# A change to a kernel

A Trainium2 kernel in Tile for eight cores. Each change is traced through the code before it is run; then its result is given, and at the end why.

## The inputs

From the reference program:

~~~python
kernel_name = 'mk_recurrent_d1_jaxref_r8_216fce'
_drawn_inputs = setup_float32
def setup_float32(seed: int=0):
    np.random.seed(seed)
    _w = jnp.asarray
    def _L0_attn_setup():
        import jax, jax.numpy as jnp
        import numpy as np
        B, T, C, H = (2, 256, 256, 16)
        HD = C // H
        BASE = 10000.0
        def _rope_tables(seq_len, d):
            p = jnp.arange(d // 2, dtype=jnp.float32)
            theta = jnp.power(BASE, -2.0 ** p / d)
            pos = jnp.arange(1, seq_len + 1, dtype=jnp.float32)[:, None]
            c = pos * theta
            ang = jnp.concatenate([c, c], axis=-1)
            return (jnp.cos(ang), jnp.sin(ang))
        def _rope(x):
            d = x.shape[-1]
            cos, sin = _rope_tables(x.shape[-2], d)
            half = d // 2
            x_rot = jnp.concatenate([-x[..., half:], x[..., :half]], axis=-1)
            return x * cos + x_rot * sin
        key = jax.random.key(0)
        k1, k2, k3 = jax.random.split(key, 3)
        x = jax.random.normal(k1, (B, T, C), dtype=jnp.float32)
        Wqkv = jax.random.normal(k2, (3 * C, C), dtype=jnp.float32) * 0.02
        bqkv = jnp.zeros((3 * C,), dtype=jnp.float32)
        Wo = jax.random.normal(k3, (C, C), dtype=jnp.float32) * 0.02
        bo = jnp.zeros((C,), dtype=jnp.float32)
        return {'x': x, 'Wqkv': Wqkv, 'bqkv': bqkv, 'Wo': Wo, 'bo': bo}
    _L0_attn_in = _L0_attn_setup()
    def _L0_ffn_setup():
        import math
        import jax, jax.numpy as jnp
        import numpy as np
        DIM = 256
        RANK = 8
        B, T = (4, 512)
        def _orthogonal(key, n):
            a = jax.random.normal(key, (n, n), dtype=jnp.float32)
            q, r = jnp.linalg.qr(a)
            q = q * jnp.sign(jnp.diagonal(r))[None, :]
            return q
        key = jax.random.key(0)
        kx, kf = jax.random.split(key)
        x = jax.random.normal(kx, (B, T, DIM), dtype=jnp.float32)
        fkeys = jax.random.split(kf, RANK)
        factors = jnp.stack([_orthogonal(fkeys[r], DIM) * (r + 1) ** (-0.5) for r in range(RANK)])
        bias = jnp.zeros((DIM,), dtype=jnp.float32)
        return {'x': x, 'factors': factors, 'bias': bias}
    _L0_ffn_in = _L0_ffn_setup()
    _d = {'L0_attn_x': _L0_attn_in['x'], 'L0_attn_Wqkv': _L0_attn_in['Wqkv'], 'L0_attn_bqkv': _L0_attn_in['bqkv'], 'L0_attn_Wo': _L0_attn_in['Wo'], 'L0_attn_bo': _L0_attn_in['bo'], 'L0_ffn_factors': _L0_ffn_in['factors'], 'L0_ffn_bias': _L0_ffn_in['bias']}
    _x0 = _d['L0_attn_x']
    _d['L0_attn_x'] = jax.random.normal(jax.random.fold_in(jax.random.key(0), 1), (4, 512, 256), dtype=_x0.dtype)
    del _x0
    return _d
def setup_float32(seed=0):
    import zlib
    import numpy as np
    out = dict(_drawn_inputs(seed))
    spreads = {'L0_attn_bqkv': (0.0, 0.754), 'L0_attn_bo': (0.0, 0.397), 'L0_ffn_bias': (0.0, 0.8)}
    factors = {'L0_attn_Wqkv': 8.0, 'L0_attn_Wo': 4.974}
    for name, (base, spread) in spreads.items():
        noise = np.random.default_rng([zlib.crc32(name.encode()), seed]).standard_normal(out[name].shape)
        drawn = base * np.exp(spread * noise) if base else spread * noise
        out[name] = jnp.asarray(drawn.astype(out[name].dtype))
    for name, factor in factors.items():
        out[name] = (out[name] * factor).astype(out[name].dtype)
    return out
def setup_inputs():
    return {k: jnp.asarray(v).astype(jnp.bfloat16) for k, v in setup_float32(0).items()}
~~~

## The kernel

This version passes the check below.

~~~python
import contextlib
import numpy as np
import ml_dtypes
import concourse.bass as bass
from concourse import mybir
from concourse.libnrt import PhysicalAddress, get_dma_mask_from_physical, logical_to_physical_core_id
F32 = mybir.dt.float32
BF = mybir.dt.bfloat16
F16 = mybir.dt.float16
AF = mybir.ActivationFunctionType
OP = mybir.AluOpType
AX = mybir.AxisListType
PSUM = bass.MemoryType.PSUM
POOL = mybir.EngineType.Pool
MROW = 22
def input_shard_spec():
    return {"L0_attn_x": (("core_a", "core_b"), None, None)}
def _consts():
    ident = np.eye(128)
    sel = np.zeros((128, 256))
    for h in range(8):
        base = (h // 4) * 128 + (h % 4) * 32
        for e in range(16):
            sel[h * 16 + e, base + e] = 1.0
        for d in range(8):
            sel[h * 16 + d + 8, base + 16 + d] = -1.0
            sel[h * 16 + d, base + 16 + d + 8] = 1.0
    for j in range(8):
        sel[:, 32 * j + MROW] = 0.0
    dup = np.zeros((128, 128))
    for a in range(128):
        for b in range(128):
            if a // 32 == b // 32 and a % 16 == b % 16 and a % 32 != MROW and b % 32 != MROW:
                dup[a, b] = 0.25
    neg = np.zeros((128, 4))
    neg[MROW::32, 2:] = -1.0
    p = np.arange(8, dtype=np.float32)
    theta = np.power(np.float32(10000.0), (-(np.float32(2.0) ** p) / np.float32(16))).astype(np.float32)
    pos = np.arange(1, 513, dtype=np.float32)[:, None]
    c = (pos * theta).astype(np.float32)
    ang = np.concatenate([c, c], axis=-1).astype(np.float64)
    tab = np.zeros((128, 512))
    for j in range(4):
        tab[32 * j:32 * j + 16] = np.cos(ang).T
        tab[32 * j + 16:32 * j + 32] = np.sin(ang).T
        tab[32 * j + MROW] = 1.0
    mains, masks, tabs = [], [], []
    def bands(row):
        mask = np.where(row[None, :] > row[:, None], -1.0e30, 0.0)
        m2 = np.tile(mask.reshape(4, 32, 128).transpose(1, 0, 2).reshape(32, 512), (4, 1))
        m1 = np.tile(mask.T.reshape(4, 32, 128).transpose(1, 0, 2).reshape(32, 512), (4, 1))
        return np.concatenate([m1, m2], axis=1)
    for par in range(2):
        row = np.concatenate([np.arange(par, 128, 2), np.arange(1 - par, 128, 2)])
        perm = np.zeros((128, 128))
        perm[row, np.arange(128)] = 1.0
        mains.append(np.concatenate([sel, perm, neg, ident, dup], axis=1))
        masks.append(bands(row))
        tb = tab.reshape(128, 4, 128).copy()
        tb[:, 1::2] = tb[:, 1::2][:, :, row]
        tabs.append(tb.reshape(128, 512))
    masks.append(bands(np.arange(128)))
    return np.stack(mains).astype(ml_dtypes.bfloat16), np.stack(masks).astype(ml_dtypes.bfloat16), np.stack(tabs).astype(np.float16)
def _peer(arm, r):
    base = arm.logical - arm.logical % 8
    phys = logical_to_physical_core_id(base + r, arm.node_id_4)
    here = int(arm) % 128
    return (PhysicalAddress.from_phys(phys, node_id=arm.node_id_4), get_dma_mask_from_physical(here, phys),
            bin(get_dma_mask_from_physical(phys, here)).count("1"))
def kernel(tc, ins, outs):
    nc = tc.nc
    x = ins["L0_attn_x"]
    wqkv, bqkv = ins["L0_attn_Wqkv"], ins["L0_attn_bqkv"]
    wo, bo = ins["L0_attn_Wo"], ins["L0_attn_bo"]
    fac, fb = ins["L0_ffn_factors"], ins["L0_ffn_bias"]
    out = outs[0]
    main_np, mask_np, tab_np = _consts()
    mask_d = nc.inline_tensor(mask_np, name="c_mask")
    main_d = nc.inline_tensor(main_np, name="c_main")
    tab_d = nc.inline_tensor(tab_np, name="c_tab")
    hp_g = nc.gpsimd.partition_id() % 2
    hp_s = nc.sync.partition_id() % 2
    hp_a = nc.scalar.partition_id() % 2
    with tc.tile_pool(name="sb", bufs=1) as sb, \
            tc.tile_pool(name="p1", bufs=2, space=PSUM) as pp1, \
            tc.tile_pool(name="p2", bufs=3, space=PSUM) as pp2, \
            tc.tile_pool(name="pym", bufs=1, space=PSUM) as pym:
        xr = sb.tile([128, 4, 256], BF, name="xr")
        cm = sb.tile([128, 644], BF, name="cm")
        mks = [sb.tile([128, 2, 4, 128], BF, name=f"mk{k}") for k in range(2)]
        wr = sb.tile([128, 3, 256], BF, name="wr")
        bcol = sb.tile([128, 4], BF, name="bcol")
        tab = sb.tile([128, 512], F16, name="tab")
        fr = sb.tile([128, 2, 8, 256], BF, name="fr")
        wor = sb.tile([128, 2, 2, 128], BF, name="wor")
        fbr = sb.tile([128, 256], BF, name="fbr")
        bor = sb.tile([128, 256], BF, name="bor")
        xq = sb.tile([128, 256], BF, name="xq")
        sel = cm[:, 0:256]
        perm = cm[:, 256:384]
        neg = cm[:, 384:388]
        ident = cm[:, 388:516]
        dup = cm[:, 516:644]
        ones = sb.tile([128, 128], BF, name="ones")
        half = sb.tile([128, 128], BF, name="half")
        mxp = [sb.tile([128, 2, 128], BF, name=f"mxp{t}") for t in range(4)]
        vt = sb.tile([128, 4, 8, 17], BF, name="vt")
        eps = sb.tile([128, 1], F32, name="eps")
        quarter = sb.tile([128, 128], BF, name="quarter")
        gat = {k: sb.tile([128, 8, 256], BF, name=f"gat{k}") for k in (1, 2, 0)}
        osum = {k: sb.tile([128, 4, 256], BF, name=f"osum{k}") for k in (2, 0)}
        yr = sb.tile([128, 2, 64], BF, name="yr")
        yt = sb.tile([128, 2, 2, 64], BF, name="yt")
        yf = {k: sb.tile([128, 128], BF, name=f"yf{k}") for k in (2, 0)}
        def wrow(s, cc):
            return wr[:, s, cc * 128:(cc + 1) * 128]
        wqk = sb.tile([128, 2, 2, 256], BF, name="wqk")
        wv = sb.tile([128, 2, 128], BF, name="wv")
        wot = sb.tile([128, 2, 256], BF, name="wot")
        bpos = sb.tile([128, 4], F32, name="bpos")
        xn = sb.tile([128, 4, 256], BF, name="xn")
        st = sb.tile([128, 4, 6], F32, name="st")
        mv = sb.tile([128, 4, 2], F32, name="mv")
        rs = sb.tile([128, 4], F32, name="rs")
        xnt = sb.tile([128, 2, 512], BF, name="xnt")
        xno = sb.tile([128, 2, 3, 128], BF, name="xno")
        qs = sb.tile([128, 2, 512], BF, name="qs")
        ks = sb.tile([128, 2, 512], BF, name="ks")
        qd = sb.tile([128, 2, 512], BF, name="qd")
        fsum = sb.tile([128, 2, 256], BF, name="fsum")
        th = sb.tile([128, 3, 256], F32, name="th")
        g2t = sb.tile([128, 3, 256], F32, name="g2t")
        xg = sb.tile([128, 256], F32, name="xg")
        zer = sb.tile([128, 512], BF, name="zer")
        ym = pym.tile([128, 512], F32, name="ym")
        qp2 = ym[:, 136:392]
        def fill(n_):
            for _ in range(n_):
                nc.tensor.matmul(ym[:], zer[:, 0:128], zer[:], start=True, stop=True)
        def fillq():
            nc.tensor.matmul(ym[:, 136:376], zer[:, 0:128], zer[:, 0:240], start=True, stop=True, skip_group_check=True)
        def fillw(ap, n_):
            for _ in range(n_):
                nc.tensor.matmul(ap, zer[:, 0:128], zer[:], start=True, stop=True, skip_group_check=True)
        def stat(t):
            nc.vector.bn_stats(st[:, t], xr[:, t])
        def aggr(t):
            nc.vector.bn_aggr(mv[:, t], st[:, t])
        def rstd(hf):
            hs = slice(2 * hf, 2 * hf + 2)
            nc.scalar.activation(rs[:, hs], mv[:, hs, 1], AF.Sqrt, bias=eps[:])
            nc.vector.reciprocal(rs[:, hs], rs[:, hs])
        def norm(t):
            nc.vector.tensor_scalar(xn[:, t], xr[:, t], mv[:, t, 0:1], rs[:, t:t + 1], OP.subtract, OP.mult)
        def xtr(hf):
            xp = pp2.tile([128, 2, 256], F32, tag="s2", name="xp")
            for t in range(2):
                for cc in range(2):
                    nc.tensor.matmul(xp[:, cc, t * 128:(t + 1) * 128], xn[:, 2 * hf + t, cc * 128:(cc + 1) * 128], perm if t else ident, start=True, stop=True)
            c = slice(256 * hf, 256 * hf + 256)
            nc.scalar.copy(xnt[:, :, c], xp[:])
        def wtr(s):
            pw = pp2.tile([128, 2, 256], F32, tag="s2", name="pw")
            for cc in range(2):
                nc.tensor.matmul(pw[:, cc], wrow(s, cc), sel, start=True, stop=True)
            nc.scalar.copy(wqk[:, s], pw[:])
        def proj(s, hf):
            c = slice(256 * hf, 256 * hf + 256)
            if hf == 0:
                pj = pp1.tile([128, 2, 512], F32, tag="s1", name="pj")
            else:
                pj = pp2.tile([128, 2, 256], F32, tag="s2", name="pj")
            pjs = [pj[:, g, 0:256] for g in range(2)]
            for g in range(2):
                for cc in range(2):
                    nc.tensor.matmul(pjs[g], wqk[:, s, cc, g * 128:(g + 1) * 128], xnt[:, cc, c],
                                     start=(cc == 0), stop=(cc == 1))
            return pjs
        def rope(s, hf, pjs):
            c = slice(256 * hf, 256 * hf + 256)
            dst = (qs, ks)[s]
            for g in range(2):
                nc.vector.scalar_tensor_tensor(dst[:, g, c], pjs[g], bpos[:, 2 * s + g:2 * s + g + 1], tab[:, c], OP.add, OP.mult)
        def rope1(s, pjs):
            dst = (qs, ks)[s]
            for g in range(2):
                qf = sb.tile([128, 256], F32, name=f"qf{s}{g}")
                nc.scalar.activation(qf[:], pjs[g], AF.Identity, bias=bpos[:, 2 * s + g:2 * s + g + 1])
                nc.gpsimd.tensor_tensor(dst[:, g, 256:512], qf[:], tab[:, 256:512], OP.mult)
        def double(hf, g):
            c = slice(256 * hf, 256 * hf + 256)
            qdp = pp2.tile([128, 256], F32, tag="s2", name="qdp")
            nc.tensor.matmul(qdp[:], dup, qs[:, g, c], start=True, stop=True)
            nc.scalar.copy(qd[:, g, c], qdp[:])
        def vproj(hf):
            vps = pp2.tile([128, 2, 128], F32, tag="s2", name="vps")
            for kl in range(2):
                kb = 2 * hf + kl
                for cc in range(2):
                    nc.tensor.matmul(vps[:, kl], xnt[:, cc, kb * 128:(kb + 1) * 128], wv[:, cc], start=(cc == 0), stop=(cc == 1))
            nc.scalar.copy(vt[:, 2 * hf:2 * hf + 2, :, 0:16], vps[:].rearrange("p k (h d) -> p k h d", h=8))
        def fadd():
            fa = sb.tile([128, 2, 4, 256], F32, name="fa")
            fb2 = sb.tile([128, 2, 2, 256], F32, name="fb2")
            nc.gpsimd.tensor_tensor(fa[:], fr[:, :, 0:4], fr[:, :, 4:8], OP.add)
            nc.gpsimd.tensor_tensor(fb2[:], fa[:, :, 0:2], fa[:, :, 2:4], OP.add)
            nc.gpsimd.tensor_tensor(fsum[:], fb2[:, :, 0], fb2[:, :, 1], OP.add)
        def gate0():
            sc = float(1.0 / np.sqrt(8.0))
            for cc in range(2):
                xv_ = xnt[:, cc].rearrange("p (h c q) -> p h c q", h=2, c=2)
                nc.gpsimd.tensor_scalar(xno[:, cc, 0].rearrange("p (h q) -> p h q", h=2), xv_[:, :, 1, 0:64], sc, None, OP.mult)
                nc.gpsimd.tensor_scalar(xno[:, cc, 1:3], xv_[:, :, 0], sc, None, OP.mult)
        def gate1(b0, nb):
            hps = pp2.tile([128, nb, 256], F32, tag="s2", name="hps")
            for k in range(nb):
                for cc in range(2):
                    nc.tensor.matmul(hps[:, k], xno[:, cc, b0 + k], fsum[:, cc], start=(cc == 0), stop=False)
                nc.tensor.matmul(hps[:, k], ones[:], fbr[:], start=False, stop=True)
            nc.scalar.activation(th[:, b0:b0 + nb], hps[:], AF.Tanh, scale=0.5)
            nc.vector.scalar_tensor_tensor(g2t[:, b0:b0 + nb], th[:, b0:b0 + nb], 1.0, hps[:], OP.add, OP.mult)
        def wotr():
            wps = pp2.tile([128, 2, 256], BF, tag="s2", name="wps")
            for cc in range(2):
                for rb in range(2):
                    nc.tensor.transpose(wps[:, cc, rb * 128:(rb + 1) * 128], wor[:, rb, cc], ident)
            nc.scalar.mul(wot[:], wps[:], 0.5)
        def gate2():
            cps = pp2.tile([128, 256], F32, tag="s2", name="cps")
            for cc in range(2):
                nc.tensor.matmul(cps[:], bcol[:, 2 + cc:3 + cc].to_broadcast([128, 128]), wot[:, cc], start=(cc == 0), stop=False)
            nc.tensor.matmul(cps[:], half[:], bor[:], start=False, stop=True)
            nc.vector.tensor_tensor(xg[:], g2t[:, 0], cps[:], OP.mult)
            nc.gpsimd.tensor_tensor(xg[:], xg[:], xq[:], OP.add)
        units = [(1, (0, 1)), (3, (0,)), (3, (1,)), (2, (0,)), (2, (1,)), (0, (0, 1))]
        n = len(units)
        pairs = [(i, p) for i in range(n) for p in range(2)]
        s1t, s2t, qd2, pts, ybs = {}, {}, {}, {}, {}
        ybase = {1: 0, 3: 376, 2: 0, 0: 376}
        def yvw(t):
            return ym[:, ybase[t]:ybase[t] + 136].rearrange("p (h d) -> p h d", h=8)
        def S1(m):
            i, p = pairs[m]
            t, gs = units[i]
            nk = 128 * (t + 1)
            ps = s1t[m] = pp1.tile([128, 2, 512], F32, tag="s1", name="s1")
            for gi, g in enumerate(gs):
                for j in (2 * p, 2 * p + 1):
                    r = slice(32 * j, 32 * j + 32)
                    nc.tensor.matmul(ps[:, j % 2, gi * nk:gi * nk + nk], qd[r, g, 128 * t:128 * t + 128], ks[r, g, 0:nk],
                                     start=(gi == 0), stop=True, skip_group_check=True)
        def band(dst, mk_, j, which, r):
            pr = slice(32 * j, 32 * j + 32)
            nc.tensor.matmul(dst[:, 32 * r:32 * r + 32], mk_[pr, which, r], ident[pr, 32 * j:32 * j + 32],
                             start=False, stop=True, skip_group_check=True)
        def M1(m):
            i, p = pairs[m]
            t, gs = units[i]
            for gi in range(len(gs)):
                c0 = 128 * (t + 1) * gi + 128 * t
                for r in range(4):
                    for jl in range(2):
                        band(s1t[m][:, jl, c0:c0 + 128], mks[1 - t % 2], 2 * p + jl, 0, r)
        def red(m):
            i, p = pairs[m]
            t, gs = units[i]
            nk, ng = 128 * (t + 1), len(gs)
            mo = mxp[t][:, gs[0]:gs[0] + ng].rearrange("p g (j e) -> p j g e", e=32)[:, 2 * p:2 * p + 2, :, MROW]
            nc.vector.tensor_reduce(mo, s1t[m][:, :, 0:ng * nk].rearrange("p j (g k) -> p j g k", g=ng), AX.X, OP.max)
        def qmax(i):
            t, gs = units[i]
            ng = len(gs)
            for gi, g in enumerate(gs):
                o_ = qp2[:, gi * 128:gi * 128 + 128]
                nc.tensor.matmul(o_, dup, qs[:, g, 128 * t:128 * t + 128], start=True, stop=False)
                nc.tensor.matmul(o_, mxp[t][:, g], ident, start=False, stop=True)
            qd2[i] = sb.tile([128, ng, 128], BF, name=f"qd2{i}")
            qo, qi = qd2[i][:].rearrange("p g q -> p (g q)"), qp2[:, 0:128 * ng]
            if i == 0:
                nc.vector.tensor_copy(qo, qi)
            else:
                nc.scalar.copy(qo, qi)
            pts[i] = sb.tile([128, 4, ng, 128 * (t + 1)], BF, name=f"pt{i}")
        def S2(m):
            i, p = pairs[m ^ 1]
            t, gs = units[i]
            nk = 128 * (t + 1)
            js = (2 * p, 2 * p + 1)
            for j in js:
                s2t[i, j] = pp2.tile([128, 512], F32, tag="s2", name="s2")
            for gi, g in enumerate(gs):
                for kb in range(t + 1):
                    for j in js:
                        r = slice(32 * j, 32 * j + 32)
                        c0 = gi * nk + 128 * kb
                        nc.tensor.matmul(s2t[i, j][:, c0:c0 + 128], ks[r, g, kb * 128:(kb + 1) * 128], qd2[i][r, gi, :],
                                         start=(gi == 0 and kb == 0), stop=True, skip_group_check=True)
        def M2(m):
            i, p = pairs[m ^ 1]
            t, gs = units[i]
            nk = 128 * (t + 1)
            for gi in range(len(gs)):
                c0 = gi * nk + 128 * t
                for r in range(4):
                    for j in (2 * p, 2 * p + 1):
                        band(s2t[i, j][:, c0:c0 + 128], mks[1 - t % 2], j, 1, r)
        def ex(m, jl):
            i, p = pairs[m ^ 1]
            t, gs = units[i]
            j = 2 * p + jl
            w = 128 * (t + 1) * len(gs)
            nc.scalar.activation(pts[i][:, j].rearrange("p g k -> p (g k)"), s2t[i, j][:, 0:w], AF.Exp)
        def pv(m):
            i, p = pairs[m ^ 1]
            t, gs = units[i]
            for j in (2 * p, 2 * p + 1):
                for gi, g in enumerate(gs):
                    for kb in range(t + 1):
                        nc.tensor.matmul(yvw(t)[:, 4 * g + j, :], pts[i][:, j, gi, kb * 128:(kb + 1) * 128], vt[:, kb, 4 * g + j, :],
                                         start=(kb == 0), stop=(kb == t), skip_group_check=True)
        def fin1a(t):
            yc = sb.tile([128, 8, 17], F32, name=f"yc{t}")
            nc.scalar.copy(yc[:], yvw(t))
            return yc
        def fin1n(t, yc):
            rl = sb.tile([128, 8], F32, name=f"rl{t}")
            nc.vector.reciprocal(rl[:], yc[:, :, 16])
            yb = ybs[t] = sb.tile([128, 8, 16], BF, name=f"yb{t}")
            nc.vector.tensor_tensor(yb[:], yc[:, :, 0:16], rl[:].unsqueeze(2).to_broadcast([128, 8, 16]), OP.mult)
        def fin1b(t):
            ytp = ym[:, 264:328].bitcast(BF)
            nc.tensor.transpose(ytp, ybs[t][:].rearrange("p h d -> p (h d)"), ident)
            if t % 2:
                nc.scalar.copy(yt[:, :, t // 2, :], ytp.rearrange("p (a b) -> p a b", a=2))
            else:
                nc.vector.tensor_copy(yf[t][:], ytp)
        def exch(cc_):
            for arm in tc.SwitchCoreId([POOL], n=128):
                me = arm.logical % 8
                to, dmask, n_in = _peer(arm, me ^ 1)
                cc_.remote_dma(yr[:], yt[:, 1], remote_sem=cc_.sems[3], pid=to.pnc, routing_id=to.rid, dma_engine_mask=dmask)
                cc_.wait_inc(cc_.sems[3], n_in, acquire=[yr[:]])
        def fin2o():
            sps = pp2.tile([128, 256], F32, tag="s2", name="sps")
            nc.tensor.matmul(sps[:], yt[:, 0].rearrange("p a b -> p (a b)"), wot[:, 0], start=True, stop=False)
            nc.tensor.matmul(sps[:], yr[:].rearrange("p a b -> p (a b)"), wot[:, 1], start=False, stop=True)
            tmp = sb.tile([128, 256], F32, name="tmp1")
            nc.vector.tensor_tensor(tmp[:], sps[:], g2t[:, 0], OP.mult)
            nc.vector.tensor_tensor(gat[1][:, 0, :], tmp[:], xg[:], OP.add)
        spss = {}
        def pre(t):
            sps = spss[t] = pp2.tile([128, 256], F32, tag="s2", name="sps")
            nc.tensor.matmul(sps[:], bcol[:, 2:3].to_broadcast([128, 128]), wot[:, 0], start=True, stop=False)
            nc.tensor.matmul(sps[:], quarter[:], bor[:], start=False, stop=False)
        def fin2e(t):
            nc.tensor.matmul(spss[t][:], yf[t][:], wot[:, 0], start=False, stop=True)
        def fin2v(t):
            sps = spss[t]
            tmp = sb.tile([128, 256], F32, name=f"tmp{t}")
            nc.vector.tensor_tensor(tmp[:], sps[:], g2t[:, 1 + t // 2], OP.mult)
            nc.vector.scalar_tensor_tensor(gat[t][:, 0, :], xr[:, t], 0.5, tmp[:], OP.mult, OP.add)
        def gather(k, cc_):
            for arm in tc.SwitchCoreId([POOL], n=128):
                me = arm.logical % 8
                to, dmask, _ = _peer(arm, 0)
                if me == 0:
                    cc_.wait_inc(cc_.sems[k], sum(_peer(arm, r)[2] for r in range(1, 8)), acquire=[gat[k][:]])
                else:
                    cc_.remote_dma(gat[k][:, me, :], gat[k][:, 0, :], remote_sem=cc_.sems[k], pid=to.pnc, routing_id=to.rid,
                                   dma_engine_mask=dmask)
        def store_o():
            ov = out.rearrange("b (h c2 q hh) c -> h c2 q b hh c", h=2, c2=2, hh=2)
            for h in range(2):
                nc.sync.dma_start(out=ov[h, 1], in_=gat[1][64 * h:64 * h + 64].rearrange("p (b hh) c -> p b hh c", hh=2))
        def store_e(t):
            gv = gat[t][:].rearrange("p (b two) c -> p b two c", two=2)
            ov = out.rearrange("b (t p) c -> t p b c", p=128)
            for h in range(2):
                b_ = slice(2 * h, 2 * h + 2)
                nc.vector.tensor_tensor(osum[t][:, b_], gv[:, b_, 0], gv[:, b_, 1], OP.add)
                nc.sync.dma_start(out=ov[t][:, b_], in_=osum[t][:, b_])
        ENG = mybir.EngineType
        es = contextlib.ExitStack()
        with es:
            es.enter_context(tc.manual_schedule(engines={ENG.PE, ENG.Activation, ENG.DVE, ENG.Pool}))
            xv = x.rearrange("one (t p) c -> p (one t) c", p=128)
            nc.sync.dma_start(out=xr[:, 0:2], in_=xv[:, 0:2])
            nc.sync.dma_start(out=xr[:, 2:4], in_=xv[:, 2:4])
            wv_ = wqkv.rearrange("(s two p) c -> p s two c", two=2, p=128)
            nc.sync.dma_start(out=wr[:], in_=wv_[:, :, bass.ds(hp_s, 1), :].rearrange("p s o c -> p s (o c)"))
            nc.scalar.preload_act_table(AF.Sqrt)
            mds = main_d[bass.ds(hp_s, 1), :, :].rearrange("o p c -> p (o c)")
            md = main_d[bass.ds(hp_a, 1), :, :].rearrange("o p c -> p (o c)")
            nc.scalar.dma_start(out=cm[:, 0:516], in_=md[:, 0:516])
            bv_ = bqkv.rearrange("(s two p) -> p s two", two=2, p=128)
            nc.scalar.dma_start(out=bcol[:, 0:3], in_=bv_[:, :, bass.ds(hp_a, 1)].rearrange("p s o -> p (s o)"), allow_slow_non_contiguous=True)
            nc.scalar.dma_start(out=tab[:], in_=tab_d[bass.ds(hp_a, 1), :, :].rearrange("o p c -> p (o c)"))
            nc.sync.dma_start(out=cm[:, 516:644], in_=mds[:, 516:644])
            nc.sync.dma_start(out=mks[0][:], in_=mask_d[bass.ds(hp_s, 1), :, :].rearrange("o p (a r k) -> p (o a) r k", a=2, r=4))
            fv = fac.rearrange("r (cc p) e -> p cc r e", p=128)
            for k in range(2):
                for cc in range(2):
                    nc.sync.dma_start(out=fr[:, cc, 4 * k:4 * k + 4], in_=fv[:, cc, 4 * k:4 * k + 4])
            for cc in range(2):
                wo_ = wo.rearrange("(r p) (two c) -> p r two c", p=128, two=2)[:, :, bass.ds(hp_s if cc == 0 else 1 - hp_s, 1), :]
                nc.sync.dma_start(out=wor[:, :, cc, :], in_=wo_.rearrange("p r o c -> p r (o c)"))
            nc.sync.dma_start(out=mks[1][:], in_=mask_d[2].rearrange("p (a r k) -> p a r k", a=2, r=4))
            nc.vector.memset(zer[:], 0.0)
            nc.vector.memset(eps[:], 1e-5)
            for t in (1, 3, 2, 0):
                nc.vector.memset(mxp[t][:], 0.0)
            nc.gpsimd.memset(vt[:, :, :, 16:17], 1.0)
            nc.gpsimd.memset(fbr[:], 0.0)
            nc.gpsimd.memset(bor[:], 0.0)
            nc.gpsimd.memset(ones[:], 1.0)
            nc.gpsimd.memset(half[:], 0.5)
            nc.gpsimd.memset(quarter[:], 0.25)
            for k in (1, 2, 0):
                nc.gpsimd.memset(gat[k][:].bitcast(F32), 0.0)
            cc_ = es.enter_context(tc.collective(
                replica_groups=[list(range(8))],
                shared_outs=[gt[:] for gt in gat.values()] + [yr[:]], sems=4))
            fill(8)
            stat(0)
            stat(1)
            aggr(0)
            aggr(1)
            nc.scalar.activation(rs[:, 0:2], mv[:, 0:2, 1], AF.Sqrt, bias=eps[:])
            stat(2)
            nc.vector.reciprocal(rs[:, 0:2], rs[:, 0:2])
            norm(0)
            norm(1)
            xp0 = pp2.tile([128, 2, 256], F32, tag="s2", name="xp")
            for t in range(2):
                for cc in range(2):
                    nc.tensor.matmul(xp0[:, cc, t * 128:(t + 1) * 128], xn[:, t, cc * 128:(cc + 1) * 128], perm if t else ident, start=True, stop=True)
            wtr(0)
            stat(3)
            aggr(2)
            aggr(3)
            nc.scalar.activation(rs[:, 2:4], mv[:, 2:4, 1], AF.Sqrt, bias=eps[:])
            nc.vector.tensor_copy(xnt[:, :, 0:256], xp0[:])
            nc.vector.reciprocal(rs[:, 2:4], rs[:, 2:4])
            nc.gpsimd.dma_start(out=bcol[:, 3:4], in_=bqkv.rearrange("(s two p) -> p s two", two=2, p=128)[:, 2, bass.ds(1 - hp_g, 1)],
                                allow_slow_non_contiguous=True)
            for h in range(2):
                nc.gpsimd.dma_start(
                    out=xq[64 * h:64 * h + 64],
                    in_=x.rearrange("one (h c2 q hh) c -> h q (one c2) hh c", h=2, c2=2, hh=2)[h][:, 1, bass.ds(hp_g, 1), :].rearrange("q o c -> q (o c)"))
            nc.gpsimd.dma_start(out=fbr[0:1, :], in_=fb[:].unsqueeze(0))
            nc.gpsimd.dma_start(out=bor[0:1, :], in_=bo[:].unsqueeze(0))
            norm(2)
            norm(3)
            bps = ym[:, 400:404]
            wtr(1)
            for s in range(2):
                for g in range(2):
                    nc.tensor.matmul(bps[:, 2 * s + g:2 * s + g + 1], sel[:, g * 128:(g + 1) * 128],
                                     bcol[:, s:s + 1], start=True, stop=True)
            nc.vector.tensor_tensor(bpos[:], bps, neg, OP.add)
            pj = proj(0, 0)
            rope(0, 0, pj)
            xtr(1)
            pj = proj(1, 0)
            pvw = pp2.tile([128, 2, 128], BF, tag="s2", name="pvw")
            for cc in range(2):
                nc.tensor.transpose(pvw[:, cc], wrow(2, cc), ident)
            double(0, 0)
            nc.scalar.copy(wv[:], pvw[:])
            pjb = proj(0, 1)
            double(0, 1)
            nc.scalar.preload_act_table(AF.Exp)
            rope(1, 0, pj)
            rope(0, 1, pjb)
            S1(0)
            M1(0)
            red(0)
            pj = proj(1, 1)
            rope1(1, pj)
            S1(1)
            M1(1)
            red(1)
            double(1, 0)
            double(1, 1)
            gate0()
            fadd()
            vproj(0)
            wotr()
            S1(2)
            M1(2)
            qmax(0)
            red(2)
            vproj(1)
            S1(3)
            M1(3)
            red(3)
            LA = 4
            ends = {1: 1, 5: 3, 9: 2, 11: 0}
            for m in range(12):
                i, p = pairs[m]
                if m == 0:
                    S2(m)
                    M2(m)
                    fillw(ym[:], 2)
                if m + LA < 12:
                    S1(m + LA)
                if m > 0:
                    S2(m)
                    M2(m)
                if m + LA < 12:
                    M1(m + LA)
                    red(m + LA)
                ex(m, 0)
                if m == 0:
                    fillw(ym[:], 2)
                elif m < 11:
                    fillq()
                if m > 0:
                    pv(m - 1)
                    if m - 1 in ends:
                        k = ends[m - 1]
                        fin1n(k, fin1a(k))
                ex(m, 1)
                if p == 0 and i + 1 < n:
                    qmax(i + 1)
                if m == 5:
                    gate1(0, 2)
                if m == 6:
                    gate2()
                if m == 8:
                    gate1(2, 1)
                if m - 2 in ends:
                    fin1b(ends[m - 2])
                    if m - 2 == 5:
                        exch(cc_)
                if m == 9:
                    fin2o()
                    gather(1, cc_)
                if m == 11:
                    pre(2)
                    fin2e(2)
                    pre(0)
            pv(11)
            fin1n(0, yvw(0))
            fin2v(2)
            gather(2, cc_)
            fin1b(0)
            fin2e(0)
            fin2v(0)
            gather(0, cc_)
            store_o()
            store_e(2)
            store_e(0)
~~~

## The check

Each version is built for the chip and then run in the instruction-level simulator with its race detector on. The run must end, and the outputs must be finite and agree with the reference within bounds. A version can fail by a data race, a semaphore race, a deadlock, NaN or inf, wrong values, a read of memory that it has not written, or a refusal by the build. The simulator fills memory that was never written with NaN and refuses most reads of bytes that still belong to an earlier tile. Tile gives a tile its slot at its first write; tiles of one tag take their slots in the order in which the code first writes them, while other ready work may be reordered; a deadlock over slots is found when the kernel is built.

## Change 1, to the kernel above

~~~diff
--- before.py
+++ after.py
@@ -12,6 +12,7 @@
 AX = mybir.AxisListType
 PSUM = bass.MemoryType.PSUM
 POOL = mybir.EngineType.Pool
+SC = float(1.0 / np.sqrt(8.0))
 MROW = 22
 def input_shard_spec():
     return {"L0_attn_x": (("core_a", "core_b"), None, None)}
@@ -101,7 +102,7 @@
         neg = cm[:, 384:388]
         ident = cm[:, 388:516]
         dup = cm[:, 516:644]
-        ones = sb.tile([128, 128], BF, name="ones")
+        rt8 = sb.tile([128, 128], BF, name="rt8")
         half = sb.tile([128, 128], BF, name="half")
         mxp = [sb.tile([128, 2, 128], BF, name=f"mxp{t}") for t in range(4)]
         vt = sb.tile([128, 4, 8, 17], BF, name="vt")
@@ -123,7 +124,6 @@
         mv = sb.tile([128, 4, 2], F32, name="mv")
         rs = sb.tile([128, 4], F32, name="rs")
         xnt = sb.tile([128, 2, 512], BF, name="xnt")
-        xno = sb.tile([128, 2, 3, 128], BF, name="xno")
         qs = sb.tile([128, 2, 512], BF, name="qs")
         ks = sb.tile([128, 2, 512], BF, name="ks")
         qd = sb.tile([128, 2, 512], BF, name="qd")
@@ -205,19 +205,16 @@
             nc.gpsimd.tensor_tensor(fa[:], fr[:, :, 0:4], fr[:, :, 4:8], OP.add)
             nc.gpsimd.tensor_tensor(fb2[:], fa[:, :, 0:2], fa[:, :, 2:4], OP.add)
             nc.gpsimd.tensor_tensor(fsum[:], fb2[:, :, 0], fb2[:, :, 1], OP.add)
-        def gate0():
-            sc = float(1.0 / np.sqrt(8.0))
-            for cc in range(2):
-                xv_ = xnt[:, cc].rearrange("p (h c q) -> p h c q", h=2, c=2)
-                nc.gpsimd.tensor_scalar(xno[:, cc, 0].rearrange("p (h q) -> p h q", h=2), xv_[:, :, 1, 0:64], sc, None, OP.mult)
-                nc.gpsimd.tensor_scalar(xno[:, cc, 1:3], xv_[:, :, 0], sc, None, OP.mult)
+        def rows(cc, k):
+            v = xnt[:, cc].rearrange("p (h c q) -> p h c q", h=2, c=2)
+            return v[:, :, 1, 0:64] if k == 0 else v[:, k - 1, 0, :]
         def gate1(b0, nb):
             hps = pp2.tile([128, nb, 256], F32, tag="s2", name="hps")
             for k in range(nb):
                 for cc in range(2):
-                    nc.tensor.matmul(hps[:, k], xno[:, cc, b0 + k], fsum[:, cc], start=(cc == 0), stop=False)
-                nc.tensor.matmul(hps[:, k], ones[:], fbr[:], start=False, stop=True)
-            nc.scalar.activation(th[:, b0:b0 + nb], hps[:], AF.Tanh, scale=0.5)
+                    nc.tensor.matmul(hps[:, k], rows(cc, b0 + k), fsum[:, cc], start=(cc == 0), stop=False)
+                nc.tensor.matmul(hps[:, k], rt8[:], fbr[:], start=False, stop=True)
+            nc.scalar.activation(th[:, b0:b0 + nb], hps[:], AF.Tanh, scale=0.5 * SC)
             nc.vector.scalar_tensor_tensor(g2t[:, b0:b0 + nb], th[:, b0:b0 + nb], 1.0, hps[:], OP.add, OP.mult)
         def wotr():
             wps = pp2.tile([128, 2, 256], BF, tag="s2", name="wps")
@@ -230,7 +227,7 @@
             for cc in range(2):
                 nc.tensor.matmul(cps[:], bcol[:, 2 + cc:3 + cc].to_broadcast([128, 128]), wot[:, cc], start=(cc == 0), stop=False)
             nc.tensor.matmul(cps[:], half[:], bor[:], start=False, stop=True)
-            nc.vector.tensor_tensor(xg[:], g2t[:, 0], cps[:], OP.mult)
+            nc.vector.scalar_tensor_tensor(xg[:], cps[:], SC, g2t[:, 0], OP.mult, OP.mult)
             nc.gpsimd.tensor_tensor(xg[:], xg[:], xq[:], OP.add)
         units = [(1, (0, 1)), (3, (0,)), (3, (1,)), (2, (0,)), (2, (1,)), (0, (0, 1))]
         n = len(units)
@@ -333,7 +330,7 @@
             if t % 2:
                 nc.scalar.copy(yt[:, :, t // 2, :], ytp.rearrange("p (a b) -> p a b", a=2))
             else:
-                nc.vector.tensor_copy(yf[t][:], ytp)
+                (nc.vector.tensor_copy if t else nc.scalar.copy)(yf[t][:], ytp)
         def exch(cc_):
             for arm in tc.SwitchCoreId([POOL], n=128):
                 me = arm.logical % 8
@@ -345,7 +342,7 @@
             nc.tensor.matmul(sps[:], yt[:, 0].rearrange("p a b -> p (a b)"), wot[:, 0], start=True, stop=False)
             nc.tensor.matmul(sps[:], yr[:].rearrange("p a b -> p (a b)"), wot[:, 1], start=False, stop=True)
             tmp = sb.tile([128, 256], F32, name="tmp1")
-            nc.vector.tensor_tensor(tmp[:], sps[:], g2t[:, 0], OP.mult)
+            nc.vector.scalar_tensor_tensor(tmp[:], sps[:], SC, g2t[:, 0], OP.mult, OP.mult)
             nc.vector.tensor_tensor(gat[1][:, 0, :], tmp[:], xg[:], OP.add)
         spss = {}
         def pre(t):
@@ -357,7 +354,7 @@
         def fin2v(t):
             sps = spss[t]
             tmp = sb.tile([128, 256], F32, name=f"tmp{t}")
-            nc.vector.tensor_tensor(tmp[:], sps[:], g2t[:, 1 + t // 2], OP.mult)
+            nc.vector.scalar_tensor_tensor(tmp[:], sps[:], SC, g2t[:, 1 + t // 2], OP.mult, OP.mult)
             nc.vector.scalar_tensor_tensor(gat[t][:, 0, :], xr[:, t], 0.5, tmp[:], OP.mult, OP.add)
         def gather(k, cc_):
             for arm in tc.SwitchCoreId([POOL], n=128):
@@ -412,7 +409,9 @@
             nc.gpsimd.memset(vt[:, :, :, 16:17], 1.0)
             nc.gpsimd.memset(fbr[:], 0.0)
             nc.gpsimd.memset(bor[:], 0.0)
-            nc.gpsimd.memset(ones[:], 1.0)
+            hi = float(ml_dtypes.bfloat16(1 / SC))
+            nc.gpsimd.memset(rt8[:], 1 / SC - hi)
+            nc.gpsimd.memset(rt8[0:32], hi)
             nc.gpsimd.memset(half[:], 0.5)
             nc.gpsimd.memset(quarter[:], 0.25)
             for k in (1, 2, 0):
@@ -447,7 +446,7 @@
                 nc.gpsimd.dma_start(
                     out=xq[64 * h:64 * h + 64],
                     in_=x.rearrange("one (h c2 q hh) c -> h q (one c2) hh c", h=2, c2=2, hh=2)[h][:, 1, bass.ds(hp_g, 1), :].rearrange("q o c -> q (o c)"))
-            nc.gpsimd.dma_start(out=fbr[0:1, :], in_=fb[:].unsqueeze(0))
+            nc.gpsimd.dma_start(out=fbr[0:33:32, :], in_=fb[:].unsqueeze(0).to_broadcast([2, 256]))
             nc.gpsimd.dma_start(out=bor[0:1, :], in_=bo[:].unsqueeze(0))
             norm(2)
             norm(3)
@@ -482,7 +481,6 @@
             red(1)
             double(1, 0)
             double(1, 1)
-            gate0()
             fadd()
             vproj(0)
             wotr()
@@ -513,8 +511,10 @@
                 ex(m, 0)
                 if m == 0:
                     fillw(ym[:], 2)
-                elif m < 11:
+                elif m < 12:
                     fillq()
+                    if m in (9, 11):
+                        fillq()
                 if m > 0:
                     pv(m - 1)
                     if m - 1 in ends:
~~~

### Trace

1. The diff, in order.
 - Module constant `SC = float(1.0 / np.sqrt(8.0))`, placed after the numpy import.
 - SBUF tile `ones` becomes `rt8`, same shape and dtype.
 - Tile `xno` [128,2,3,128] BF is removed.
 - `gate0` becomes `rows(cc, k)`, a view of `xnt`. `gate1` uses it as stationary operand, uses `rt8` for the bias row, and scales tanh by `0.5 * SC`.
 - `gate2`, `fin2o` and `fin2v` use `scalar_tensor_tensor` with `SC`.
 - `fin1b` copies for t=0 on ScalarE instead of VectorE.
 - Two memsets fill `rt8`.
 - The `fbr` DMA writes partitions 0 and 32 from a broadcast source.
 - The `gate0()` call goes away.
 - `fillq` also runs at m=11, and twice at m=9 and m=11, on `ym[:, 136:376]`.

2. Names. Does anything still read `ones`, `xno` or `gate0`? `ones` was read only in `gate1`, which now reads `rt8[:]`. `xno` was read only in `gate1`. The call to `gate0` is deleted. `SC` is global before `kernel` runs, and `hi` is assigned on the line before the memsets that use it. No name dangles, and SBUF use shrinks by 1536 bytes per partition.

3. Which columns does `rows` pick? `xnt[:, cc]` has 512 columns as h (step 256), c (step 128), q (step 1).
 - k=0: `v[:, :, 1, 0:64]` is columns 128..191 and 384..447, as the old `xv_[:, :, 1, 0:64]`.
 - k=1: `v[:, 0, 0, :]` is columns 0..127.
 - k=2: `v[:, 1, 0, :]` is columns 256..383. The old `xno[:, cc, 1:3]` held h=0 and h=1 of `xv_[:, :, 0]`, the same two.
 `gate1(0, 2)` uses k=0,1 and `gate1(2, 1)` uses k=2. The output rows keep their order.

4. Is the k=0 operand legal? Its shape is [128,2,64], steps 256 and 1, so it does not merge into one dim. The partitions come from dim 0 and step one row. The Trainium skill, on SBUF operands, describes an operand as a start address with step/count pairs in a 4-D layout, and reports measured TensorE stationary reads with a further step. So the hardware form exists: 2*64 = 128 columns against 128 output partitions. The printed matmuls flatten such operands (`yt[:, 0].rearrange("p a b -> p (a b)")`), but that one is contiguous. Whether the builder insists on two dims is not visible in the printed lines; this remains a residual risk.

5. Who writes `xnt` before `gate1`? Columns 0..255 come from `nc.vector.tensor_copy(xnt[:, :, 0:256], xp0[:])` and 256..511 from `xtr(1)`. Both precede the m loop, and `gate1(0, 2)` comes at m=5. Nothing writes `xnt` later, so losing the Pool copy loses no protection. The remaining cross-engine dependency on the tile is generated by Tile from the read itself.

6. Bias arithmetic. `1/SC` = 2.828427. Near it bf16 steps by 1/64, so `hi` = 181/64 = 2.828125 and the rest is about 0.000302. `rt8[:]` gets the rest on all partitions, then `rt8[0:32]` gets `hi`. `fbr` is zero except rows 0 and 32, which hold `fb`. The contraction gives hi*fb + lo*fb = fb/SC to high precision. `hps` is therefore the old value divided by SC. Could the two memsets land in the wrong order? They overlap only on partitions 0..31, and each Pool core works through its own 16 partitions in instruction order; the write-after-write is also tracked by Tile.

7. The DMA `fbr[0:33:32, :]` has rows 0 and 32: shape [2,256], against `fb[:].unsqueeze(0).to_broadcast([2, 256])`, shape [2,256], both BF. Does the partition step of 32 misaddress? The skill's DMA rule makes only non-leading dims that step partitions go wrong; here dim 0 carries the step. A repeated source is allowed by the same rules, and no destination element is named twice. The slowest dims are 2 and 2, and completion still reaches 16. The earlier `nc.gpsimd.memset(fbr[:], 0.0)` overlaps the destination, so Tile orders the DMA after it, and `gate1` after the DMA. Row 32 would otherwise be zero, not unwritten.

8. Is SC applied once everywhere? Tanh gets 0.5*SC*hps, the old argument. `g2t` = (th+1)*hps is old/SC. Its readers are `gate2` (index 0), `fin2o` (index 0) and `fin2v` (1 + t//2, so 1 for t=0 and 2 for t=2). Each now multiplies by `SC` once. `gate2` gives cps*SC*g2t, then adds `xq`, unscaled as before. The order of `gate1` blocks matches: index 2 is made at m=8, and `fin2v(2)` follows the loop. Dropping the bf16 rounding of `xno` only tightens the result.

9. Operand legality of the three new VectorE instructions: in0 is PSUM (`cps` or `sps`), in1 is SBUF `g2t`, scalar an immediate, output SBUF F32. Only one tensor input is in PSUM, within the limit of one. `rope` already uses this instruction with a PSUM first input.

10. `fin1b(0)`: t=0 takes the else branch and `nc.scalar.copy`; t=2 keeps VectorE. ScalarE reads `ytp` as bf16 in PSUM at a multiple of its size and writes SBUF `yf[0]`. Could it wait in a circle? Chain: `fin1n(0, yvw(0))` on VectorE writes `yb0`, PE transposes, ScalarE copies, PE runs `fin2e(0)`, VectorE runs `fin2v(0)`. VectorE's intervening `fin2v(2)` needs only `fin2e(2)` from m=11. Every wait points backwards, so no cycle arises.

11. The `fillq` additions. Columns 136..375: `yvw` occupies 0..135 for t=1,2 and 376..511 for t=3,0, so no y data is overwritten. `start=True` does clear the accumulate bits across the whole bank, by the skill's zero-region rule. Is a group open then?
 - m=9: order is ex(9,0), fillq, fillq, pv(8). Each pv group runs kb=0..t consecutively inside one `pv`, so none is open. `qmax(5)` came at m=8; its `qp2` columns 136..391 are already consumed by the `nc.scalar.copy` into `qd2[5]`, which Tile orders before the overwrite.
 - m=11: fillq twice, then pv(10), and only afterwards `fin1b(2)` writes `ytp` 264..327. The m=7 transpose was copied out long before. pv(10) and pv(11) are t=0, each with kb=0 alone, so they start fresh.
 - m=1, 5 and 10 are unchanged, one fillq each; m=0 still takes `fillw`.

12. Bank conflicts on `ym`: at m=10, `fin1a(2)` reads the bank on ScalarE. The new m=11 `fillq` is a PE write to the same tile, so Tile serializes the pair; that ScalarE copy precedes ex(11,0) and needs nothing later. The accumulating `spss` tiles live in other banks, so the clears do not touch them.

13. Slots: no PSUM pool tag gains or loses a tile; `hps`, `cps` and `sps` keep their positions in tag `s2`. The three-slot rotation is the same and releases still follow the same readers on the same engines. Removing `gate0` only lets Pool reach `fadd` earlier.

14. Forecast: no ordering or numerical fault emerges. The riskiest new access is the three-dim stationary view for k=0, supported by the multi-dim operand form; the next is the strided `fbr` write, closed by its step lying in dim 0. A build refusal over either is the main remaining way to fail. A pass is expected.

Verdict before the run: it passes the check (chance of passing: 80 in 100).

### Result

The version was refused by the build.

~~~text
AssertionError: matmul: the stationary operand (lhsT) lowers to [[1024, 128], [256, 2], [1, 64]], which must be a [K, M] pattern with exactly one free dimension (got 3 dims including the partition dim); slice or rearrange lhsT so its free dims merge (the compiler back end: "RHS AP can only have one free dimension")
~~~

## Trying a fix

The build refuses a stationary operand of pattern [[1024, 128], [256, 2], [1, 64]]: two free dims where one is allowed. It is `v[:, :, 1, 0:64]`, which `rows(cc, 0)` hands to the matmul in `gate1(0, 2)`: 64 columns of `xnt` from 128, then 64 from 384, a jump of 256. Step 4 named this risk but left it open. The removed `gate0` had packed these columns into `xno`. For k = 1 and 2 `rows` gives 128 adjacent columns, so only k = 0 breaks the rule. A repair has to give each matmul one run. Two 64-column matmul groups, writing output partitions 0..63 and 64..127, keep the direct read of `xnt`; a packed copy would bring back Pool work that the change removed.

~~~diff
--- before.py
+++ after.py
@@ -208,11 +208,15 @@
         def rows(cc, k):
             v = xnt[:, cc].rearrange("p (h c q) -> p h c q", h=2, c=2)
-            return v[:, :, 1, 0:64] if k == 0 else v[:, k - 1, 0, :]
+            return [v[:, h, 1, 0:64] for h in range(2)] if k == 0 else [v[:, k - 1, 0, :]]
         def gate1(b0, nb):
             hps = pp2.tile([128, nb, 256], F32, tag="s2", name="hps")
             for k in range(nb):
-                for cc in range(2):
-                    nc.tensor.matmul(hps[:, k], rows(cc, b0 + k), fsum[:, cc], start=(cc == 0), stop=False)
-                nc.tensor.matmul(hps[:, k], rt8[:], fbr[:], start=False, stop=True)
+                nh = 1 if b0 + k else 2
+                w = 128 // nh
+                for h in range(nh):
+                    o_ = hps[h * w:h * w + w, k]
+                    for cc in range(2):
+                        nc.tensor.matmul(o_, rows(cc, b0 + k)[h], fsum[:, cc], start=(cc == 0), stop=False)
+                    nc.tensor.matmul(o_, rt8[:, 0:w], fbr[:], start=False, stop=True)
             nc.scalar.activation(th[:, b0:b0 + nb], hps[:], AF.Tanh, scale=0.5 * SC)
             nc.vector.scalar_tensor_tensor(g2t[:, b0:b0 + nb], th[:, b0:b0 + nb], 1.0, hps[:], OP.add, OP.mult)
~~~

Every stationary operand of `gate1` now has one free dim of 64 or 128 elements. Each half closes its group, bias included, before the next starts, and the halves clear different quadrants of the bank. Row order in `hps` stays. Three matmuls are added and no tile. The new risk is the output that starts at partition 64, an aligned column tile; all operands still span 128 rows. A numerical fault hidden by the refusal seems unlikely. Chance of passing: 89 in 100.

The patched version passed the check.

The run confirms that the build accepts the split operands and that outputs, races and slots pass with the whole change in place; the patched version was not run on a chip. The patch cures the fault: each stationary operand that `gate1` takes from `xnt` is a single run of columns. It keeps the removal of `xno` and the Pool copies, and gives up only the single group for k = 0, with three matmuls added. No other printed lhsT needs mending.

## Why change 1 failed

The refusal itself states the deciding rule: lhsT must be a [K, M] pattern with one free dimension. Two free dims merge only when the outer step equals the inner step times the inner count, and the k = 0 view does not meet that. Before the change, `gate0` copied these columns into `xno`, so the matmul read the contiguous `xno[:, cc, b0 + k]`.

On a chip. The build refuses this version, so no program exists and nothing reaches a chip.

The trace in hindsight. Step 4 went wrong. It asked the right question and found that the k=0 operand "does not merge into one dim", then treated the operand as acceptable because "the hardware form exists". It assumed that a general operand form with several step/count pairs, and measured stationary reads with a further step, go far to settle what the builder allows for lhsT. They do not: the message states a narrower rule for this operand.

The printed code gave warning. In the printed matmuls and transposes the stationary operands come down to one free dimension, and `yt[:, 0].rearrange("p a b -> p (a b)")` is flattened expressly. Step 4 noted the flattening and left the matter as "a residual risk".

Step 14 then called this view "supported by the multi-dim operand form", which was the same unproved inference. The patched version passed with the rest of the change as it stood, so the run showed no second fault.

To carry over. When a change drops a staging copy and feeds a strided view directly to a matmul as lhsT, write out its step/count list and check that the free dims merge into one: the outer step must equal the inner step times the inner count.
